# A change to a kernel

A Trainium2 kernel in raw Bass. Each change is traced through the code before it is run; then its result is given, and at the end why.

## The inputs

From the reference program:

~~~python
kernel_name = 'mk_macaron_d2_jaxref_r8_3e36d1'
~~~

The reference program's inputs, by name, type and shape:

~~~text
L0_attn_x: float32 [8, 256, 128]
L0_attn_Wqkv: float32 [384, 128]
L0_attn_Wout: float32 [128, 128]
L0_attn_bout: float32 [128]
L0_ffn_gate_w: float32 [128, 8]
L0_ffn_w1: float32 [8, 128, 512]
L0_ffn_w2: float32 [8, 512, 128]
L1_attn_W_q: float32 [128, 128]
L1_attn_b_q: float32 [128]
L1_attn_W_k: float32 [128, 128]
L1_attn_b_k: float32 [128]
L1_attn_W_v: float32 [128, 128]
L1_attn_b_v: float32 [128]
L1_attn_W_o: float32 [128, 128]
L1_attn_b_o: float32 [128]
L1_attn_rel_k_table: float32 [5, 8]
L1_attn_rel_v_table: float32 [5, 8]
L1_ffn_gate_W: float32 [8, 128]
L1_ffn_w1_e: float32 [8, 128, 512]
L1_ffn_w3_e: float32 [8, 128, 512]
L1_ffn_w2_e: float32 [8, 512, 128]
L1_ffn_w1_s: float32 [8, 128, 64]
L1_ffn_w3_s: float32 [8, 128, 64]
L1_ffn_w2_s: float32 [8, 64, 128]
~~~

## The kernel

This version passes the check below. Parts that the changes do not touch are left out, as marked.

~~~python
from contextlib import ExitStack
import numpy as np
import concourse.bass as bass
from concourse import mybir
FP32 = mybir.dt.float32
BF16 = mybir.dt.bfloat16
FP32R = mybir.dt.float32r
I32 = mybir.dt.int32
U32 = mybir.dt.uint32
ALU = mybir.AluOpType
ACT = mybir.ActivationFunctionType
AX = mybir.AxisListType
P = 128
B, S, D = 8, 256, 128
# ... lines 15 to 38 left out
CAP = 2 * S // E
# ... lines 40 to 77 left out
        views, at = {}, 0
# ... lines 79 to 96 left out
class Landed:
    def __init__(self, net, name, many):
        self.sem, self.base = net.shared(name)
        net.counts[name] = self.base + 16 * many
    def at(self, n):
        return self.base + 16 * n
class Chain:
    def __init__(self, eng, sem, base=0):
        self.eng, self.sem, self.base, self.n = eng, sem, base, 0
    def __call__(self, ins):
        ins.then_inc(self.sem, 1)
        self.n += 1
        return self.base + self.n
    def then_wait(self, ins):
        self.eng.wait_ge(self.sem, self(ins))
class Tally:
    def __init__(self, net, name, per, turns=B):
        self.sem, self.base = net.shared(name)
        self.new = self.base == 0
        self.per = per
        net.counts[name] = self.base + turns * per
    def prime(self, eng):
        if self.new:
            eng.sem_inc(self.sem, 1)
    def at(self, n, k):
        return n * self.per + (self.base + k + 1)
class Spread:
    def __init__(self, net, name):
        self.net = net
# ... lines 126 to 132 left out
        net, v = self.net, self.net.nc.vector
# ... lines 134 to 144 left out
        at = slice(g * GROUP, (g + 1) * GROUP)
        v.tensor_scalar_add(net.vareps[:, at], net.mv[:, at, 1], EPS).then_inc(self.var_ready, 1)
    def gpsimd(self, pool, groups=range(T // GROUP)):
        net = self.net
# ... lines 149 to 155 left out
class Front:
    def __init__(self, net, name, gate_w, normed, early):
        self.net, self.gate_w, self.normed, self.early = net, gate_w, normed, early
# ... lines 159 to 165 left out
        self.exps = Tally(net, "front_exps", 1, 1)
# ... lines 167 to 191 left out
        net = self.net
# ... lines 193 to 199 left out
        net, nc = self.net, self.net.nc
# ... lines 201 to 204 left out
        net, at = self.net, self.columns(g)
# ... lines 206 to 214 left out
        net = self.net
        return net.nc.tensor.matmul(net.bank[7][:, t * E:(t + 1) * E], net.xnT[:, t * P:(t + 1) * P], self.gate_w,
                                    start=True, stop=True)
    def vector(self, dve, chain, unit):
        net, v = self.net, self.net.nc.vector
# ... lines 220 to 243 left out
        dve.wait_ge(self.exps.sem, self.exps.at(0, 1))
# ... lines 245 to 251 left out
        net, nc = self.net, self.net.nc
# ... lines 253 to 257 left out
    def exponentials(self, act):
        net = self.net
        act.wait_ge(self.logit.sem, self.logit.at(0, 1))
        net.nc.scalar.activation(net.prob[:, :, :], net.logit[:, :, :], ACT.Exp).then_inc(self.exps.sem, 1)
    def turn(self, pe, g):
        net = self.net
# ... lines 264 to 283 left out
    at = slice(t, t + 1)
    return ops.tensor_scalar(dst, net.x[:, at, :].rearrange("p a d -> p (a d)"), net.mv[:, at, 0],
                                       net.rstd[:, at], ALU.subtract, ALU.mult)
class ExpertChoice:
    def __init__(self, net, name, gate_w, w1, w2, loaded, weights=None, attention=None):
        self.net, self.gate_w, self.w1, self.w2, self.weights = net, gate_w, w1, w2, weights
        self.before = net.ready
# ... lines 291 to 299 left out
        self.exps = Tally(net, "choice_exps", 1, HALVES)
# ... lines 301 to 307 left out
        pairs = B // 2
        self.prepared = Tally(net, "choice_prepared", 4, pairs)
        self.split_steps = Tally(net, "choice_split_steps", 12, pairs)
        self.gathered = Tally(net, "choice_gathered", 2, pairs)
        self.xgT = Tally(net, "choice_xgT", 2, pairs)
        self.bcast = Tally(net, "choice_bcast", E // 2, pairs)
        self.spread = Tally(net, "choice_spread", E // 2, pairs)
        self.up = Tally(net, "choice_up", E, pairs)
        self.hidden = Tally(net, "choice_hidden", E, pairs)
        self.down = Tally(net, "choice_down", E, pairs)
        self.ycopied = Tally(net, "choice_ycopied", E, pairs)
        self.combined = Tally(net, "choice_combined", E, pairs)
        self.summed = Tally(net, "choice_summed", E, pairs)
        self.added = Tally(net, "choice_added", 2, pairs)
        net.ready = (self.added.sem, self.added.at(pairs, 0))
# ... lines 323 to 339 left out
        net, v, at = self.net, self.net.nc.vector, self.tiles_of(h)
# ... lines 341 to 346 left out
    def probabilities(self, dve, h):
        net, v, at, chain = self.net, self.net.nc.vector, self.tiles_of(h), self.chains[h]
        dve.wait_ge(self.exps.sem, self.exps.at(h, 1))
# ... lines 350 to 356 left out
        net, v = self.net, self.net.nc.vector
# ... lines 358 to 360 left out
        net, v, chain = self.net, self.net.nc.vector, self.chains[h]
# ... lines 362 to 366 left out
        net, v, chain = self.net, self.net.nc.vector, self.chains[h]
# ... lines 368 to 374 left out
    def gates_and_positions(self, dve, h):
        net, v, at = self.net, self.net.nc.vector, self.tiles_of(h)
        dve.wait_ge(self.turned.sem, self.turned.at(h, 1))
        for k, dst in enumerate((net.gate, net.pos)):
# ... lines 379 to 382 left out
    def prime_vector(self, dve):
        for t in (self.xn, self.logit, self.router_steps, self.picked, self.routed, self.prepared,
                  self.spread, self.summed, self.added):
            t.prime(dve)
    def vector(self, dve):
        net, v = self.net, self.net.nc.vector
# ... lines 389 to 484 left out
        net, g = self.net, self.net.nc.gpsimd
# ... lines 486 to 520 left out
    def exponentials(self, act, h):
        at = self.tiles_of(h)
        act.wait_ge(self.logit.sem, self.logit.at(h, 1))
        self.net.nc.scalar.activation(self.net.prob[:, at, :], self.net.logit[:, at, :], ACT.Exp
                                      ).then_inc(self.exps.sem, 1)
    def prime_scalar(self, act):
        for t in (self.xnT, self.exps, self.xgT, self.hidden, self.ycopied):
            t.prime(act)
    def scalar(self, act):
        net, nc = self.net, self.net.nc
# ... lines 531 to 572 left out
        net = self.net
# ... lines 574 to 581 left out
        net = self.net
# ... lines 583 to 589 left out
        net = self.net
# ... lines 591 to 596 left out
    def turn_choice(self, pe, h):
        net = self.net
        pe.wait_ge(self.picked.sem, self.picked.at(h, 1))
        for k, src in enumerate((net.gateT, net.posT)):
# ... lines 601 to 604 left out
    def prime_tensor(self, pe):
        for t in (self.xnT_psum, self.logits, self.probT_psum, self.turned, self.gathered, self.bcast,
                  self.up, self.down, self.combined):
            t.prime(pe)
    def tensor(self, pe):
        net, nc, mm = self.net, self.net.nc, self.net.nc.tensor.matmul
# ... lines 611 to 697 left out
    net.shared_upper = net.late_rounded[:, net.choice_at + CHOICE_WORDS - 2 * F:]
    net.rowsels = v["row_selectors"].rearrange("r (i m) -> r i m", i=2)
    net.posTb = [v["pick_number_T_bf16"][:, h * S:(h + 1) * S] for h in range(HALVES)]
    net.posT = v["pick_number_T"]
    front = net.kv2[:, :, :, :, :].rearrange("p a b c d -> p (a b c d)"), net.xnT
    net.half_normed = [f[:, 0:HALF * D].rearrange("p (t d) -> p t d", t=HALF) for f in front]
    net.half_xnT = [f[:, HALF * D:2 * HALF * D] for f in front]
    net.probT, net.leftT, net.gateT = v["prob_T"], v["left_T"], v["gate_T"]
    net.pos = v["pick_number"].rearrange("p (t e) -> p t e", e=E)
    net.y = v["pick_results"].rearrange("p (a d) -> p a d", a=2)
    net.xnq = net.prod2[:, :, :, :].rearrange("p a b d -> p (a b) d")
    net.pick = net.xnT_upper.rearrange("p (q e k) -> p q e k", q=4, e=E)
    parts = net.xnT_lower[:, 0:2 * 4 * D].rearrange("p (i q d) -> p i q d", i=2, q=4)
    net.xnq_upper, net.xnq_lower = parts[:, 0], parts[:, 1]
    third = net.choice_at // 3
    net.back = net.late[:, third:2 * third].rearrange("p (a k) -> p a k", a=4)
    net.xgT = net.late[:, 2 * third:3 * third].rearrange("p (e b k) -> p e b k", e=E, b=2)
    net.numbers = net.sb("numbers_row", [P, CAP])
    net.number_col = net.sb("numbers_column", [P, 1])
    net.choice_steps = net.sem("choice_constants_steps")
    net.choice_const = net.sem("choice_constants_ready")
def choice_constants(net, pool):
    g = net.nc.gpsimd
    g.iota(net.numbers[:, :], [[1, CAP]], base=1, channel_multiplier=0, allow_small_or_imprecise_dtypes=True)
    g.memset(net.rowsels[:, :, :], 1.0).then_inc(net.choice_steps, 1)
    g.iota(net.number_col[:, :], [[0, 1]], base=1, channel_multiplier=1,
# ... lines 724 to 729 left out
    for i in range(2):
        part = view[:, i * E:(i + 1) * E, :, :]
        ins = g.affine_select(out=part, in_=part, compare_op=ALU.is_equal, fill=0.0, base=-2 * E * i,
                              pattern=[[-1, E], [-E, 2], [0, CAP]], channel_multiplier=1)
# ... lines 734 to 738 left out
    at = T * D
    net.normed_rows = v["normed"].rearrange("p (t d) -> p t d", t=T)
    net.back_rows = net.late[:, 0:T * TOP * D].rearrange("p (t k d) -> p t k d", t=T, k=TOP)
    after = T * D + 2 * 2 * P
    net.block_rows = net.late[:, after:after + FETCHED * D].rearrange("p (s d) -> p s d", s=FETCHED)
    net.block_T = net.late_rounded[:, at:at + 4 * P].rearrange("p (i s k) -> p i s k", i=2, s=2)
    net.at_row = v["at_row"].rearrange("p (s k) -> p s k", s=RING)
    net.in_block = v["in_block"].rearrange("p (c i b) -> p c i b", c=T * TOP, i=2)
    net.which_block = net.xnT[:, 0:T * TOP * BLOCKS].rearrange("p (c b) -> p c b", c=T * TOP)
    net.results = net.xnT[:, 0:SLOTS * D].rearrange("p (s d) -> p s d", s=SLOTS)
    net.hidden = net.hid[:, 0].rearrange("p (s f) k -> p s (f k)", s=2)
    net.hiddenT = net.hid[:, 1].rearrange("p (s f) k -> p s f k", s=2)
    net.place = net.sb("row_places", [P, T, TOP], U32)
    small = net.v[:, :, :, :].rearrange("p a b d -> p (a b d)")
    net.choice_gate = small[:, 0:32].rearrange("p (t k) -> p t k", k=TOP)
    net.choice_block = small[:, 32:64].rearrange("p (t k) -> p t k", k=TOP)
    net.choice_row = small[:, 64:96].rearrange("p (t k) -> p t k", k=TOP)
    net.choice_parts = small[:, 96:160].bitcast(U32).rearrange("p (i t k) -> p i t k", i=2, k=TOP)
    net.sorted = small[:, 160:160 + 2 * BLOCKS].rearrange("p (i b) -> p i b", i=2)
    net.source = small[:, 240:240 + BLOCKS].bitcast(U32)
    net.empty = small[:, 280:280 + BLOCKS]
    net.target = small[:, 320:320 + BLOCKS].bitcast(U32)
    net.chosen = net.sb("chosen_bf16", [P, T, E], BF16)
    net.blocks = net.sb("blocks_by_expert", [P, E])
    net.block_end = net.sb("block_ends", [P, E])
    net.expert_of = net.sb("expert_of_block", [1, BLOCKS], I32)
    net.before_it = net.sb("tokens_before", [P, P], BF16)
    net.every = net.sb("tokens_all", [P, P], BF16)
    net.resume = net.sb("scan_resume", [P, E, T])
    net.block_sizes = net.sb("block_sizes", [P, T])
    net.block_numbers = net.sb("block_numbers", [P, BLOCKS])
    net.row_numbers = net.sb("row_numbers", [P, P])
    net.choice_number = net.sb("choice_numbers", [P, T, TOP])
    net.token_steps = net.sem("token_constants_steps")
    net.token_const = net.sem("token_constants_ready")
def token_constants(net, pool):
# ... lines 775 to 778 left out
    g.iota(net.block_sizes[:, :], [[P, T]], base=0, channel_multiplier=0, allow_small_or_imprecise_dtypes=True)
    g.iota(net.row_numbers[:, :], [[1, P]], base=0, channel_multiplier=0, allow_small_or_imprecise_dtypes=True)
    g.iota(net.choice_number[:, :, :], [[TOP * P, T], [1, TOP]], base=1, channel_multiplier=TOP,
           allow_small_or_imprecise_dtypes=True)
    g.iota(net.block_numbers[:, :], [[1, BLOCKS]], base=0, channel_multiplier=0,
           allow_small_or_imprecise_dtypes=True).then_inc(net.token_steps, 1)
    pool.wait_ge(net.token_steps, 1)
    g.affine_select(out=net.before_it[:, :], in_=net.before_it[:, :], compare_op=ALU.is_ge, fill=0.0, base=-1,
                    pattern=[[1, P]], channel_multiplier=-1)
# ... lines 788 to 790 left out
        self.net, self.whole, self.lower_parts, self.uppers, self.loaded = net, whole, lower, uppers, loaded
# ... lines 792 to 802 left out
class TokenChoice:
    def __init__(self, net, name, gate_w, w2, weights, expert=None):
        self.net, self.w2, self.weights = net, w2, weights
        self.before = net.ready
# ... lines 807 to 814 left out
        self.units = lead + [("routed", b) for b in range(BLOCKS)] + [("shared", t) for t in range(lead_units, T)]
        n = len(self.units)
# ... lines 817 to 840 left out
        net.ready = (self.added.sem, self.added.at(1, 0))
    def group_done(self, g):
        return self.added.sem, self.added.at(0, (3, 5, 7, 8)[g])
    def sync(self, sp):
        net = self.net
        rows = self.token_rows.rearrange("(t p) d -> p t d", p=P)
        for g, landed in enumerate(self.stored):
# ... lines 848 to 850 left out
        for slot, landed in enumerate(self.returned):
            sp.wait_ge(landed.sem, landed.at(len(range(slot, BLOCKS, SLOTS))))
        results = self.result_rows.rearrange("(t p k) d -> p t (k d)", p=P, k=TOP)
        for g, landed in enumerate(self.back):
# ... lines 855 to 857 left out
    def prime_vector(self, dve):
        for t in (self.front.xn, self.front.lower, self.front.logit, self.router_steps, self.selected, self.placed,
                  self.experts, self.gated, self.out, self.rows_lower, self.at_row, self.indexed, self.added):
            t.prime(dve)
    def vector(self, dve):
        net, v = self.net, self.net.nc.vector
# ... lines 864 to 878 left out
        def out(i):
            kind, n = self.units[i]
# ... lines 881 to 891 left out
        def step(i):
            if i + 1 < len(self.units):
# ... lines 894 to 921 left out
        for i in range(late + 8, len(self.units) + 1):
# ... lines 923 to 933 left out
        net, at = self.net, slice(g * GROUP, (g + 1) * GROUP)
# ... lines 935 to 1002 left out
    def block_experts(self, dve, chain):
        net, v = self.net, self.net.nc.vector
        after = net.accb[0:1, :, :].rearrange("p a d -> p (a d)")[:, 0:BLOCKS * E].rearrange("p (n e) -> p n e", e=E)
        chain.then_wait(v.tensor_tensor(after, net.block_numbers[0:1, :].unsqueeze(2).to_broadcast([1, BLOCKS, E]),
                                        net.block_end[0:1, :].unsqueeze(1).to_broadcast([1, BLOCKS, E]), ALU.is_ge))
# ... lines 1008 to 1045 left out
    def prime_scalar(self, act):
        for t in (self.front.xnT, self.front.exps, self.act, self.hidT, self.rows_upper):
            t.prime(act)
    def scalar(self, act):
# ... lines 1050 to 1068 left out
        for i in range(len(self.units) + 1):
            if i >= 1:
                hidden_T(i - 1)
            if i + 1 < len(self.units):
# ... lines 1073 to 1080 left out
    def prime_tensor(self, pe):
        for t in (self.front.xnT_psum, self.front.logits, self.counted, self.up, self.turned, self.down, self.rowsT,
                  self.moved):
            t.prime(pe)
    def tensor(self, pe):
# ... lines 1086 to 1100 left out
        def halves(w, i):
            kind, n = self.units[i]
# ... lines 1103 to 1107 left out
        def up(i):
            kind, n = self.units[i]
            pe.wait_ge(self.gated.sem, self.gated.at(0, max(i - 1, 0)))
            if kind == "shared":
                pe.wait_ge(*self.front.lower_ready(n // GROUP))
                high, low = (part[:, n * P:(n + 1) * P] for part in (net.xnT_upper, net.xnT_lower))
# ... lines 1114 to 1130 left out
            pe.wait_ge(self.rows_lower.sem, self.rows_lower.at(0, b))
            nc.tensor.transpose(net.bank[7][:, 0:P], net.block_rows[:, slot, :],
                                net.ident[:, :]).then_inc(self.rowsT.sem, 1)
        def turn_hidden(i):
            pe.wait_ge(self.gated.sem, self.gated.at(0, i + 1))
            pe.wait_ge(self.hidT.sem, self.hidT.at(0, i))
            for f in range(FT):
                ins = nc.tensor.transpose(net.bank[4][:, f * P:(f + 1) * P],
                                          net.hidden[:, i % 2, f * P:(f + 1) * P], net.ident[:, :])
            ins.then_inc(self.turned.sem, 1)
        def down(i):
            kind, n = self.units[i]
            pe.wait_ge(self.hidT.sem, self.hidT.at(0, i + 1))
            pe.wait_ge(self.out.sem, self.out.at(0, max(i - 1, 0)))
            for f in range(FT):
                if kind == "shared":
                    w2 = self.w2[:, E, f, :]
                else:
                    w2 = self.w2[:, :, :, :].rearrange("p e f d -> p (e f d)")[:, bass.ds(expert[i] + f * D, D)]
                ins = mm(net.bank[5 + i % 2][:, 0:D], net.hiddenT[:, i % 2, f, :], w2, start=(f == 0),
                         stop=(f == FT - 1))
            ins.then_inc(self.down.sem, 1)
        def move(c):
            if c % RING == 0:
                pe.wait_ge(self.placed.sem, self.placed.at(0, c // RING + 1))
                pe.wait_ge(self.at_row.sem, self.at_row.at(0, c // RING + 1))
            mm(net.bank[7][:, 3 * P:3 * P + 2 * BLOCKS], net.at_row[:, c % RING, :],
               net.in_block[:, c, :, :].rearrange("p i b -> p (i b)"), start=(c == 0),
               stop=(c == T * TOP - 1)).then_inc(self.moved.sem, 1)
        up(0)
        for i in range(len(self.units) + 1):
            if i + 1 < len(self.units):
                up(i + 1)
            if i == self.late + 1:
                count()
            if self.front.early and i == 0:
                self.front.turn(pe, T // GROUP - 1)
            if self.front.early and i == 1:
                self.front.group_logits(pe, T // GROUP - 1)
            ahead = i + 2 - self.first_block
            if 0 <= ahead < BLOCKS:
                read_expert(ahead)
                turn_rows(ahead)
            if i >= 1:
                down(i - 1)
            if i < len(self.units):
                turn_hidden(i)
            r = i - 4 - self.late
            if 0 <= r < T * TOP // RING:
                for c in range(r * RING, (r + 1) * RING):
                    move(c)
VS = 32
ST = 32
CH = P // ST
SHIFT = slice(3 * HD, 3 * HD + 2)
CODE = 5
MASKED = slice(3 * HD + 2, 3 * HD + 2 + CODE)
SCALE = float(HD) ** -0.5
class Attention:
    def __init__(self, net, name, rel, w):
        self.net, self.name, self.rel, self.w = net, name, rel, w
        self.before = net.ready
        self.follow = None
        self.pairs = ((0, 0), (1, 0), (1, 1)) if rel else ((0, 0), (1, 1))
        self.units = [(qt, kt, u) for qt, kt in self.pairs for u in range(2)]
        nu = len(self.units)
        self.units_first = sum(1 for qt, _, _ in self.units if qt == 0)
        self.spread = Spread(net, name)
        self.xn = Tally(net, "attn_xn", 1)
        self.xnT_psum = Tally(net, "attn_xnT_psum", 1)
        self.xnT = Tally(net, "attn_xnT", 1)
        self.proj = Tally(net, "attn_proj", 2)
        self.proj_read = Tally(net, "attn_proj_read", 2)
        self.stacks = Tally(net, "attn_stacks", 1)
        self.stackT = Tally(net, "attn_stackT", 4)
        self.stackTm = Tally(net, "attn_stackTm", 2)
        self.qkT = Tally(net, "attn_qkT", 4)
        self.a_scored = Tally(net, "attn_a_scored", nu)
        self.amax = Tally(net, "attn_amax", nu)
        self.mparts = Tally(net, "attn_mparts", 1)
# ... lines 1211 to 1216 stand in the diff
        self.attended = Tally(net, "attn_attended", 2)
        self.oT_psum = Tally(net, "attn_oT_psum", 1)
        self.oT = Tally(net, "attn_oT", 1)
        self.y = Tally(net, "attn_y", 1)
        self.added = Tally(net, "attn_added", 1)
        self.biased = Tally(net, "attn_biased", 1)
        self.front_steps = Tally(net, "attn_front_steps", 11 if rel else 2)
        self.max_steps = Tally(net, "attn_max_steps", 5 if rel else 3)
        self.back_steps = Tally(net, "attn_back_steps", 9 if rel else 5)
        self.vready = Tally(net, "attn_vready", 1)
        self.pvT = Tally(net, "attn_pvT", 2)
        self.pv_tokens = Tally(net, "attn_pv_tokens", 2)
        net.ready = (self.added.sem, self.added.at(B, 0))
    def permute(self, copy, dst, src, back=False):
        if self.rel:
            return copy(dst[:, 0:S], src[:, 0:S])
        for tt in range(TPB):
            runs = ((slice(tt * P, tt * P + 120), slice(tt * 120, tt * 120 + 120)),
                    (slice(tt * P + 120, tt * P + 128), slice(240 + tt, 255 + tt, 2)))
            for patched, natural in runs:
                to, fro = (natural, patched) if back else (patched, natural)
                ins = copy(dst[:, to], src[:, fro])
        return ins
    def turns(self, eng, first, step):
        first()
        for n in range(B):
            step(n, n % 2, n + 1 < B, n + 2 < B)
    def prime_vector(self, dve):
        for t in (self.xn, self.proj_read, self.stacks, self.amax, self.mparts, self.special, self.attended,
                  self.added, self.vready, self.front_steps, self.max_steps, self.back_steps):
            t.prime(dve)
    def vector(self, dve):
        net, v = self.net, self.net.nc.vector
        if self.before:
            dve.wait_ge(*self.before)
        self.spread.vector(dve, 0)
        if self.rel:
            corner_mask(net, dve)
        self.spread.wait(dve, 0)
        def normalise(n):
            dve.wait_ge(self.xnT_psum.sem, self.xnT_psum.at(n, 0))
            for tt in range(TPB):
                t = n * TPB + tt
                at = slice(t, t + 1) if isinstance(t, int) else bass.ds(t, 1)
                ins = v.tensor_scalar(net.xn[:, tt, :], net.x[:, at, :].rearrange("p a d -> p (a d)"),
                                      net.mv[:, at, 0], net.rstd[:, at], ALU.subtract, ALU.mult)
            ins.then_inc(self.xn.sem, 1)
        def project(n, b, tt, chain):
            if self.rel:
                dve.wait_ge(self.proj.sem, self.proj.at(n, tt + 1))
                main, shifted = net.bank[4], net.bank[5]
                two = lambda c: c.rearrange("p (i d) -> p i d", i=2)
                chain(v.tensor_tensor(net.qk[:, :, tt, :], two(main[:, 0:2 * D]), two(net.add_far[:, 0:2 * D]), ALU.add))
                chain(v.tensor_tensor(net.v[:, b, tt, :], main[:, 2 * D:3 * D], net.add_far[:, 2 * D:3 * D], ALU.add))
                chain(v.tensor_tensor(net.kv2[:, b, tt, 0, :], main[:, D:3 * D], net.add_self[:, :], ALU.add))
                v.tensor_tensor(net.kv2[:, b, tt, 1, :], shifted[:, 0:2 * D], net.add_prev[:, :],
                                ALU.add).then_inc(self.proj_read.sem, 1)
        def split(n, b, chain, between=lambda: None, then=lambda: None):
            dve.wait_ge(self.proj_read.sem, self.proj_read.at(n, 2))
            heads = lambda c: c.rearrange("p t (h d) -> p (t h) d", d=HD)
            slots = lambda c: c.rearrange("p t h (s d) -> p (t h) s d", d=HD)
            q, k = heads(net.qk[:, 0]), heads(net.qk[:, 1])
            qs, ks = (slots(c[:, :, :, 0:3 * HD]) for c in (net.qs_rounded[:, b], net.ks_rounded))
            twice = [P, TPB * H, 2, HD]
            chain(v.tensor_copy(qs[:, :, 0:2, :], q.unsqueeze(2).to_broadcast(twice)))
            chain.then_wait(v.tensor_copy(ks[:, :, 0:3:2, :], k.unsqueeze(2).to_broadcast(twice)))
            between()
            v.memset(net.qs[:, b, :, :, SHIFT].rearrange("p t h s -> p (t h) s"), 0.0)
            v.tensor_tensor(qs[:, :, 2, :], q, qs[:, :, 0, :], ALU.subtract)
            v.tensor_tensor(ks[:, :, 1, :], k, ks[:, :, 0, :], ALU.subtract).then_inc(self.stacks.sem, 1)
            then()
        def special_scores(n, b, chain):
            if not self.rel:
                return
            sp = net.sp[:, b]
            for tt in range(TPB):
                ins = v.tensor_tensor(net.prod[:, tt, :, :], net.kv2[:, b, tt, :, 0:D],
                                      net.qk[:, 0, tt, :].unsqueeze(1).to_broadcast([P, 2, D]), ALU.mult)
            chain.then_wait(ins)
            chain.then_wait(v.reduce_sum(
# ... lines 1297 to 1299 left out
        def special_values(n, b, chain):
            sp = net.sp[:, b]
            dve.wait_ge(self.pspecial.sem, self.pspecial.at(n, 1))
            if self.rel:
# ... lines 1304 to 1313 left out
        def largest(n, a):
            qt, kt, u = self.units[a]
            dve.wait_ge(self.a_scored.sem, self.a_scored.at(n, a + 1))
            out = net.mx[:, int(kt != qt), qt, :].rearrange("p (c r) -> p r c", r=CH)[:, 2 * u:2 * u + 2, :]
            v.reduce_max(out, net.scores[:, 0].rearrange("p r (c k) -> p r c k", c=CH), AX.X).then_inc(self.amax.sem, 1)
        def maximum(n, b, chain):
            dve.wait_ge(self.amax.sem, self.amax.at(n, len(self.units)))
            m = net.mx[:, 0, :, :]
            sp = net.sp[:, b]
            if self.rel:
# ... lines 1324 to 1332 left out
            if self.rel:
# ... lines 1334 to 1337 left out
        def finish(n, qt, chain):
            dve.wait_ge(self.pv_tokens.sem, self.pv_tokens.at(n, qt + 1))
            pv = net.bank[6 + qt].rearrange("p (r c s) -> p c r s", r=CH, s=VS)
            den = net.den[:, qt, :]
            chain.then_wait(v.tensor_tensor(den.rearrange("p (c r) -> p c r", r=CH), pv[:, :, :, HD],
                                            net.spsum[:, qt, :].rearrange("p (c r) -> p c r", r=CH), ALU.add))
            chain.then_wait(v.reciprocal(den, den))
            heads = lambda rows: rows.rearrange("p (c r d) -> p c r d", r=CH, d=HD)
            o = heads(net.att[:, qt, :])
            src = pv[:, :, :, 0:HD]
            if self.rel:
                chain.then_wait(v.tensor_tensor(o, src, heads(net.prod2[:, qt, 0, :]), ALU.add))
                src = o
            share = den.rearrange("p (c r) -> p c r", r=CH).unsqueeze(3).to_broadcast([P, CH, CH, HD])
# ... lines 1352 to 1363 left out
            else:
                dve.wait_ge(self.pv.sem, self.pv.at(n, 0))
                ins = v.tensor_copy(net.vaug[:, :, :, 0:HD],
                                    net.v[:, b].rearrange("p t (h d) -> p t h d", d=HD))
            ins.then_inc(self.vready.sem, 1)
        def chain_of(tally, n):
            return Chain(dve, tally.sem, tally.at(n, 0))
        def first():
            normalise(0)
            front = chain_of(self.front_steps, 0)
            dve.wait_ge(net.att_const, 1)
            for tt in range(TPB):
                project(0, 0, tt, front)
            split(0, 0, front)
            normalise(1)
            special_scores(0, 0, front)
            assert front.n == self.front_steps.per, front.n
            for g in range(1, T // GROUP):
                self.spread.vector(dve, g)
            self.spread.wait(dve, T // GROUP - 1)
            project_and_maximise(0, 0)
            values(0, 0)
        def project_and_maximise(n, b, with_max=True, with_front=True, then=lambda: None, late=lambda: None):
            most = len(self.units)
            if with_front:
                front = chain_of(self.front_steps, n + 1)
            maxima = iter(range(most))
            def some(many):
                for _ in range(many if with_max else 0):
                    largest(n, next(maxima))
            some(1)
            late()
            if with_front:
                project(n + 1, 1 - b, 0, front)
            some(1)
            if with_front:
                project(n + 1, 1 - b, 1, front)
                split(n + 1, 1 - b, front, lambda: some(1), lambda: some(int(most > 4)))
                some(1)
                special_scores(n + 1, 1 - b, front)
                assert front.n == self.front_steps.per, front.n
            for a in maxima if with_max else ():
                largest(n, a)
            then()
            if with_max:
                longest = chain_of(self.max_steps, n)
                maximum(n, b, longest)
                assert longest.n == self.max_steps.per, longest.n
        def step(n, b, with_max, with_front):
            back = chain_of(self.back_steps, n)
            if with_front:
                normalise(n + 2)
            special_values(n, b, back)
            if self.follow and n in (B - 4, B - 3):
                k = n - (B - 4)
                dve.wait_ge(self.added.sem, self.added.at(2 * k + 1, 1))
                self.follow.statistics(dve, 0, k)
            if self.follow and n == B - 1:
                self.follow.largest_logits(dve, 0)
                self.follow.probabilities(dve, 0)
                self.follow.probabilities_turned(dve, 0)
                self.follow.best_eight(dve, 0, range(0, 3))
            late = (lambda: None) if isinstance(n, int) and n == 0 else (lambda: add(n - 1))
            def then():
                if self.follow and n == B - 1:
                    self.follow.best_eight(dve, 0, range(3, 6))
                finish(n, 0, back)
                if self.follow and n == B - 1:
                    self.follow.best_eight(dve, 0, range(6, 7))
            project_and_maximise(n + 1, 1 - b, with_max, with_front, then, late)
            if with_max:
                values(n + 1, 1 - b)
            finish(n, 1, back)
            assert back.n == self.back_steps.per, back.n
            if self.follow and n == B - 1:
                self.follow.best_eight(dve, 0, range(7, 8))
                self.follow.positions(dve, 0)
            if not with_max:
                add(n)
        self.turns(dve, first, step)
# ... lines 1444 to 1449 stand in the diff
            if self.follow and n == B - 1:
                self.follow.group_front(pool, 0, 0)
            xt = net.x[:, n * TPB:(n + 1) * TPB, :]
# ... lines 1453 to 1458 stand in the diff
    def prime_scalar(self, act):
        for t in (self.xnT, self.qkT, self.qTb, self.exps, self.pspecial, self.pvT, self.oT):
            t.prime(act)
    def scalar(self, act):
        net, nc = self.net, self.net.nc
        def normed(n):
            act.wait_ge(self.xnT_psum.sem, self.xnT_psum.at(n, 1))
            self.permute(nc.scalar.copy, net.xnTb[:, 1:1 + S], net.bank[4][:, 0:S]).then_inc(self.xnT.sem, 1)
        def stacked(n, b, groups):
            for g in groups:
                dst = (net.qT[:, 0], net.kT[:, b, 0], net.qT[:, 1], net.kT[:, b, 1])[g]
                act.wait_ge(self.stackT.sem, self.stackT.at(n, g + 1))
                nc.scalar.copy(dst.rearrange("p j t -> p (j t)"), net.bank[4 + g % 2]).then_inc(self.qkT.sem, 1)
        def projected(n, b, tt):
            act.wait_ge(self.proj.sem, self.proj.at(n, tt + 1))
            if tt == 0 and n:
                act.wait_ge(self.stacks.sem, self.stacks.at(n - 1, 1))
            if tt == 0 and n >= 2:
                act.wait_ge(self.vready.sem, self.vready.at(n - 2, 1))
            main = net.bank[4]
            nc.scalar.copy(net.qk[:, :, tt, :], main[:, 0:2 * D].rearrange("p (i d) -> p i d", i=2))
            nc.scalar.copy(net.v[:, b, tt, :], main[:, 2 * D:3 * D]).then_inc(self.proj_read.sem, 1)
        def shifted_queries(n):
            for tt in range(TPB):
                act.wait_ge(self.stackTm.sem, self.stackTm.at(n, tt + 1))
                nc.scalar.copy(net.qTm[:, tt].rearrange("p j t -> p (j t)"), net.bank[6 + tt]
                               ).then_inc(self.qTb.sem, 1)
        def special(n, b):
            act.wait_ge(self.special.sem, self.special.at(n, 1))
            sp = net.sp[:, b] if self.rel else net.sp[:, b, :, 0, :]
            nc.scalar.activation(sp, sp, ACT.Exp).then_inc(self.pspecial.sem, 1)
        def exponentials(n, after_first=lambda: None):
            for i in range(len(self.units)):
                act.wait_ge(self.b_scored.sem, self.b_scored.at(n, i + 1))
                act.wait_ge(self.pv.sem, self.pv.at(n, max(i - 1, 0)))
                nc.scalar.activation(net.pT[:, i % 2, :, :], net.scores[:, 1], ACT.Exp).then_inc(self.exps.sem, 1)
                if i == 0:
                    after_first()
                if i == self.units_first:
                    by_head(n, 0)
                if self.follow and n == B - 2 and i < 2:
                    self.follow.copy_group(act, 0, i)
            by_head(n, 1)
        def by_head(n, qt):
            act.wait_ge(self.pv.sem, self.pv.at(n, (self.units_first, len(self.units))[qt]))
            nc.scalar.copy(net.pvT[:, qt, :], net.bank[6 + qt]).then_inc(self.pvT.sem, 1)
        def turned(n):
            act.wait_ge(self.oT_psum.sem, self.oT_psum.at(n, 1))
            self.permute(nc.scalar.copy, net.oT[:, :], net.bank[5][:, S:2 * S], back=True).then_inc(self.oT.sem, 1)
        def project(n, b):
            for tt in range(0 if self.rel else TPB):
                projected(n, b, tt)
        def first():
            for n in range(2):
                normed(n)
                project(n, n)
                stacked(n, n, range(4))
        def step(n, b, with_max, with_front):
            special(n, b)
            if self.follow and n == B - 1:
                self.follow.exponentials(act, 0)
            shifted_queries(n)
            if not (isinstance(n, int) and n == 0):
                turned(n - 1)
            if with_front:
                normed(n + 2)
            exponentials(n, (lambda: project(n + 2, b)) if with_front else (lambda: None))
            if with_front:
                stacked(n + 2, b, range(4))
            if not with_max:
                turned(n)
        self.turns(act, first, step)
    def prime_tensor(self, pe):
        for t in (self.xnT_psum, self.proj, self.stackT, self.stackTm, self.a_scored, self.b_scored, self.pv,
                  self.pv_tokens, self.oT_psum, self.y):
            t.prime(pe)
    def tensor(self, pe):
        net, nc, mm = self.net, self.net.nc, self.net.nc.tensor.matmul
        w = self.w
        nu = len(self.units)
        pe.wait_ge(net.att_const, 1)
        pe.wait_ge(*w["loaded"])
        def score(slot, left, right, u, mask):
            for r in range(2 if mask is not None else 0):
                mm(net.scores[:, slot, r, :], net.identb[:, :], mask.unsqueeze(1).to_broadcast([P, CH, P]), start=True,
                   stop=False, skip_group_check=True)
            for c in range(CH):
                for r in range(2):
                    rows = slice(ST * (2 * u + r), ST * (2 * u + r + 1))
                    ins = mm(net.scores[:, slot, r, c * P:(c + 1) * P], left[rows, c, :], right[rows, c, :],
                             start=mask is None, stop=(mask is None or c == CH - 1), skip_group_check=True)
            return ins
        def turn_normed(n):
            pe.wait_ge(self.xn.sem, self.xn.at(n, 1))
            pe.wait_ge(self.qkT.sem, self.qkT.at(n, 0))
            for tt in range(TPB):
                ins = nc.tensor.transpose(net.bank[4][:, tt * P:(tt + 1) * P], net.xn[:, tt, :], net.ident[:, :])
            ins.then_inc(self.xnT_psum.sem, 1)
        def project(n, tt):
            pe.wait_ge(self.xnT.sem, self.xnT.at(n, 1))
            pe.wait_ge(self.proj_read.sem, self.proj_read.at(n, tt))
            ins = mm(net.bank[4][:, 0:3 * D], net.xnTb[:, 1 + tt * P:1 + (tt + 1) * P], w["qkv"],
                     start=True, stop=True)
            if self.rel:
                if tt == 0 and not (isinstance(n, int) and n < 3):
                    pe.wait_ge(self.added.sem, self.added.at(n - 3, 1))
                ins = mm(net.bank[5][:, 0:2 * D], net.xnTb[:, tt * P:(tt + 1) * P], w["qkv"][:, D:3 * D],
                         start=True, stop=True)
            ins.then_inc(self.proj.sem, 1)
        def turn_stack(src, bank):
            for j in range(H // CH):
                ins = nc.tensor.transpose(bank[:, j * P:(j + 1) * P],
                                          src[:, CH * j:CH * (j + 1), :].rearrange("p h s -> p (h s)"), net.ident[:, :])
            return ins
        def stacks(n, b, groups):
            for g in groups:
                if g == 0:
                    pe.wait_ge(self.stacks.sem, self.stacks.at(n, 1))
                    pe.wait_ge(self.proj_read.sem, self.proj_read.at(n, 2))
                if g == 1 and not (isinstance(n, int) and n < 3):
                    pe.wait_ge(self.added.sem, self.added.at(n - 3, 1))
                if g >= 2:
                    pe.wait_ge(self.qkT.sem, self.qkT.at(n, g - 1))
                src = (net.qs[:, b, 0], net.ks[:, 0], net.qs[:, b, 1], net.ks[:, 1])[g]
                turn_stack(src, net.bank[4 + g % 2]).then_inc(self.stackT.sem, 1)
        def query_scores(n, b, a):
            qt, kt, u = self.units[a]
            if a == 0:
                pe.wait_ge(self.qkT.sem, self.qkT.at(n, 4))
            pe.wait_ge(self.amax.sem, self.amax.at(n, a))
            score(0, net.qT[:, qt], net.kT[:, b, kt], u, w["mask"] if kt == qt else None).then_inc(self.a_scored.sem, 1)
        def key_scores(n, b, i):
            qt, kt, u = self.units[i]
# ... lines 1592 to 1598 stand in the diff
            for tt in range(TPB):
                turn_stack(net.qs[:, b, tt], net.bank[6 + tt]).then_inc(self.stackTm.sem, 1)
        def values(n, b, i):
            qt, kt, u = self.units[i]
# ... lines 1603 to 1608 stand in the diff
                    ins = mm(net.bank[6 + qt][VS * c:VS * (c + 1), r * P:(r + 1) * P], net.vaug[:, kt, CH * c + r, :],
                             net.pT[:, i % 2, r % 2, c * P:(c + 1) * P], start=(first and r == 0),
                             stop=(kt == qt and r == CH - 1), skip_group_check=True)
            ins.then_inc(self.pv.sem, 1)
        def by_token(n, qt):
            pe.wait_ge(self.pvT.sem, self.pvT.at(n, qt + 1))
            for c in range(H // 4):
                ins = nc.tensor.transpose(net.bank[6 + qt][:, c * P:(c + 1) * P], net.pvT[:, qt, c * P:(c + 1) * P],
                                          net.ident[:, :])
            ins.then_inc(self.pv_tokens.sem, 1)
        def turn_attended(n):
            pe.wait_ge(self.attended.sem, self.attended.at(n, 2))
            if not (isinstance(n, int) and n + 2 >= B):
                pe.wait_ge(self.qkT.sem, self.qkT.at(n + 2, 4))
            for tt in range(TPB):
                ins = nc.tensor.transpose(net.bank[5][:, S + tt * P:S + (tt + 1) * P], net.att[:, tt, :],
                                          net.ident[:, :])
            ins.then_inc(self.oT_psum.sem, 1)
        def output(n):
            pe.wait_ge(self.oT.sem, self.oT.at(n, 1))
            for tt in range(TPB):
                y = net.bank[5][:, S + tt * D:S + (tt + 1) * D]
                ins = mm(y, net.oT[:, tt * P:(tt + 1) * P], w["out"], start=True, stop=True)
            ins.then_inc(self.y.sem, 1)
        def first():
            turn_normed(0)
            project(0, 0)
            project(0, 1)
            stacks(0, 0, range(4))
            turn_normed(1)
            for a in range(nu):
                query_scores(0, 0, a)
                if a < TPB:
                    project(1, a)
            stacks(1, 1, range(4))
            shifted_queries(0, 0)
        def step(n, b, with_max, with_front):
            if with_max:
                query_scores(n + 1, 1 - b, 0)
            if with_front:
                turn_normed(n + 2)
            if self.follow and n == B - 1:
                self.follow.turn_probabilities(pe, 0)
            key_scores(n, b, 0)
            if self.follow and n == B - 2:
                self.follow.turn_group(pe, 0, 0)
            if not (isinstance(n, int) and n == 0):
                output(n - 1)
            if with_front:
                project(n + 2, 0)
            if with_max:
                query_scores(n + 1, 1 - b, 1)
            if with_front:
                project(n + 2, 1)
            for i in range(nu):
                if i + 1 < nu:
                    key_scores(n, b, i + 1)
                values(n, b, i)
                if with_max and i + 2 < nu:
                    query_scores(n + 1, 1 - b, i + 2)
                if self.follow and n == B - 2 and i == 0:
                    pe.wait_ge(self.added.sem, self.added.at(n - 1, 1))
                    self.follow.turn_group(pe, 0, 1)
                if i == self.units_first:
                    by_token(n, 0)
            if with_front:
                stacks(n + 2, b, (0, 1))
            by_token(n, 1)
            if with_front:
                stacks(n + 2, b, (2, 3))
            if self.follow and n == B - 2:
                self.follow.router_logits(pe, 0)
            if with_max:
                shifted_queries(n + 1, 1 - b)
            turn_attended(n)
            if not with_max:
                output(n)
            if self.follow and n == B - 1:
                self.follow.turn_choice(pe, 0)
        self.turns(pe, first, step)
def attention_buffers(net):
# ... lines 1690 to 1709 left out
    stacks = TPB * (H // CH) * P
    net.late, net.late_rounded = net.sb_twice("stacks_and_choice", [P, 3 * stacks + CHOICE_WORDS])
    net.qTm = net.late_rounded[:, 0:stacks].rearrange("p (t u k) -> p t u k", t=TPB, k=P)
    net.kT = net.late_rounded[:, stacks:3 * stacks].rearrange("p (b t u k) -> p b t u k", b=2, t=TPB, k=P)
    net.choice_at = 3 * stacks
    net.pT = net.xnT[:, :].rearrange("p (a b k) -> p a b k", a=2, b=2)
# ... lines 1716 to 1735 left out
def attention_constants(net, block_gpsimd):
# ... lines 1737 to 1746 left out
    for i, (base, sign) in enumerate(((-2, 1), (-2, -1))):
        g.affine_select(out=net.causal[:, i, :], in_=net.causal[:, i, :], compare_op=ALU.is_ge, fill=NEG,
                        base=base, pattern=[[-sign, P]], channel_multiplier=sign)
    g.affine_select(out=net.first_row[:, :], in_=net.first_row[:, :], compare_op=ALU.is_ge, fill=NEG, base=-1,
                    pattern=[[0, 1]], channel_multiplier=1)
    g.affine_select(out=net.short_row[:, :], in_=net.short_row[:, :], compare_op=ALU.is_ge, fill=NEG, base=-120,
                    pattern=[[0, 1]], channel_multiplier=1)
    g.affine_select(out=net.last_row[:, :], in_=net.last_row[:, :], compare_op=ALU.is_equal, fill=0.0, base=1 - P,
                    pattern=[[0, 1]], channel_multiplier=1)
    whole = net.member[:, 0:120].rearrange("p (b i r) -> p b i r", b=3, r=2)
    g.affine_select(out=whole, in_=whole, compare_op=ALU.is_equal, fill=0.0, base=0,
                    pattern=[[-2, 3], [0, 20], [-1, 2]], channel_multiplier=1)
    chain.then_wait(g.affine_select(out=net.member[:, 120:128], in_=net.member[:, 120:128], compare_op=ALU.is_equal,
                                    fill=0.0, base=-6, pattern=[[0, 8]], channel_multiplier=1))
# ... lines 1761 to 1799 left out
def build(nc, x, l0_qkv, l0_out, l0_bout, l1_q, l1_k, l1_v, l1_bq, l1_bk, l1_bv, l1_out, l1_bout, rel_k, rel_v,
          l0_gate, l0_w1, l0_w2, l1_gate, l1_w1, l1_w3, l1_w2, l1_s1, l1_s3, l1_s2, out, stages=range(6)):
    with ExitStack() as ctx:
# ... lines 1803 to 1825 left out
        patched = dict(qkv=net.wqkv0[:, :], out=l0_wout[:, :], bias=l0_bias[:, :], loaded=(att_loaded, 4 * 16),
                       mask=None, maskT=None)
        causal = dict(qkv=net.wqkv1[:, :], out=l1_wout[:, :], bias=l1_bias[:, :], loaded=(att_loaded, 4 * 16),
                      mask=net.causal[:, 0, :], maskT=net.causal[:, 1, :])
# ... lines 1830 to 1846 left out
        def _(sp):
            for g, loaded in enumerate(net.xload):
# ... lines 1849 to 1857 left out
            for i, w in enumerate((l1_q, l1_k, l1_v)):
                sp.dma_start(net.wqkv1[:, i * D:(i + 1) * D], w).then_inc(net.biases, 16)
            for i, b in enumerate((l1_bq, l1_bk, l1_bv)):
                sp.dma_start(net.bias[:, i * D:(i + 1) * D], row(b).to_broadcast([P, D])).then_inc(net.biases, 16)
            for i, t in enumerate((rel_k, rel_v)):
# ... lines 1863 to 1878 left out
            for g, stored in enumerate(stores):
# ... lines 1880 to 1885 left out
        def _(pool):
# ... lines 1887 to 1889 left out
            nc.gpsimd.affine_select(out=net.ident[:, :], in_=net.ident[:, :], compare_op=ALU.is_equal, fill=0.0,
                                    base=0, pattern=[[-1, P]], channel_multiplier=1).then_inc(net.const, 1)
            pool.wait_ge(net.const, 3)
            nc.gpsimd.tensor_copy(net.identb[:, :], net.ident[:, :]).then_inc(net.const, 1)
            made[0].split_steps.prime(pool)
# ... lines 1895 to 1905 left out
        def _(dve):
# ... lines 1907 to 1913 left out
        def _(act):
# ... lines 1915 to 1919 left out
        def _(pe):
# ... lines 1921 to 1946 left out
~~~

## The check

Each version is built for the chip and then run in the instruction-level simulator with its race detector on. The run must end, and the outputs must be finite and agree with the reference within bounds. A version can fail by a data race, a semaphore race, a deadlock, NaN or inf, wrong values, a read of memory that it has not written, or a refusal by the build. The simulator fills memory that was never written with NaN and refuses most reads of bytes that still belong to an earlier tile.

## Change 1, to the kernel above

~~~diff
--- before.py
+++ after.py
@@ -1211,6 +1211,7 @@
         self.qTb = Tally(net, "attn_qTb", 2)
         self.b_scored = Tally(net, "attn_b_scored", nu)
         self.exps = Tally(net, "attn_exps", nu)
+        self.masked = Tally(net, "attn_masked", sum(2 for qt, kt in self.pairs if qt == kt)) if rel else None
         self.pv = Tally(net, "attn_pv", nu)
         self.special = Tally(net, "attn_special", 1)
         self.pspecial = Tally(net, "attn_pspecial", 1)
@@ -1444,6 +1445,8 @@
     def gpsimd(self, pool):
         net, g = self.net, self.net.nc.gpsimd
         self.biased.prime(pool)
+        if self.rel:
+            self.masked.prime(pool)
         self.spread.gpsimd(pool)
         pool.wait_ge(*self.w["loaded"])
         for n in range(B):
@@ -1453,6 +1456,13 @@
             pool.wait_ge(self.xn.sem, self.xn.at(n, 1))
             g.tensor_tensor(xt, xt, self.w["bias"].unsqueeze(1).to_broadcast([P, TPB, D]),
                             ALU.add).then_inc(self.biased.sem, 1)
+            for i, (qt, kt, u) in enumerate(self.units if self.rel else ()):
+                if qt == kt:
+                    pool.wait_ge(self.exps.sem, self.exps.at(n, i + 1))
+                    part = net.pT[:, i % 2, :, :].rearrange("p r (c q) -> p (r c) q", c=CH)
+                    g.affine_select(out=part, in_=part, compare_op=ALU.is_ge, fill=0.0, base=-2,
+                                    pattern=[[0, 2 * CH], [1, P]],
+                                    channel_multiplier=-1).then_inc(self.masked.sem, 1)
         if self.follow:
             self.follow.group_front(pool, 0, 1)
             pool.wait_ge(self.stacks.sem, self.stacks.at(B - 1, 1))
@@ -1592,7 +1602,7 @@
             if i == 0:
                 pe.wait_ge(self.qTb.sem, self.qTb.at(n, 2))
             pe.wait_ge(self.exps.sem, self.exps.at(n, i))
-            score(1, net.kT[:, b, kt], net.qTm[:, qt], u, w["maskT"] if kt == qt else None).then_inc(self.b_scored.sem, 1)
+            score(1, net.kT[:, b, kt], net.qTm[:, qt], u, None).then_inc(self.b_scored.sem, 1)
         def shifted_queries(n, b):
             pe.wait_ge(self.mparts.sem, self.mparts.at(n, 1))
             pe.wait_ge(self.attended.sem, self.attended.at(n, 0))
@@ -1603,6 +1613,8 @@
             if i == 0:
                 pe.wait_ge(self.vready.sem, self.vready.at(n, 1))
             pe.wait_ge(self.exps.sem, self.exps.at(n, i + 1))
+            if self.rel and qt == kt:
+                pe.wait_ge(self.masked.sem, self.masked.at(n, sum(1 for q, k, _ in self.units[:i + 1] if q == k)))
             first = all(t != qt for t, _, _ in self.units[:i])
             for r in range(2 * u, 2 * u + 2):
                 for c in range(CH):
~~~

### Trace

1. The hunks in order.
 - `__init__`: new Tally `attn_masked`, only when `rel`; per = 2 for each pair with qt == kt, so 4, over B = 8 turns. Otherwise None.
 - `gpsimd` start: `self.masked.prime(pool)` when `rel`.
 - `gpsimd` loop: after the `biased` add, for diagonal units, a wait on `attn_exps`, an in-place `affine_select` on `net.pT[:, i % 2]` (SBUF), +1 on `attn_masked`.
 - `key_scores`: the `maskT` operand becomes None; this touches `net.scores[:, 1]` (two PSUM banks).
 - `values`: TensorE also waits on `attn_masked` for diagonal units.

2. Who loses a mask? `patched` has `maskT=None` already, and its pairs (0,0),(1,1) are the non-rel form. The causal dictionary carries `maskT=net.causal[:, 1, :]`; the three pairs (0,0),(1,0),(1,1) under `rel` are the causal form. The line joining `rel` to `causal` is left out, but `project` adds far, self and previous terms only for `rel`, which matches `rel_k, rel_v` and the base of -2. The non-rel stage therefore sees no change in its scores.

3. Is the predicate the same? The old transposed mask used i = 1, base -2, sign -1: pattern `[[1, P]]`, channel multiplier -1, keeping 0 where q - p - 2 >= 0 and NEG elsewhere. The new select has base -2, pattern `[[0, 8],[1, 128]]`, multiplier -1: keep where q - p - 2 >= 0, else 0.0. At p = 0, q = 1 the value is -1, filled; at q = 2 it is 0, kept. In `score(1, ...)` the left operand is `kT`, so partitions are keys, and the free axis is queries. The two agree.

4. Does the view match? `net.pT` is `xnT` split p (a b k) with a = 2, b = 2. The activation writes `net.pT[:, i % 2, :, :]` from two banks of 512, and `values` reads `[:, i % 2, r % 2, c * P:(c + 1) * P]`. Splitting 512 into c = 4, q = 128 and merging r with c gives [128, 8, 128] at a uniform step of 128. The pattern counts 8 and 128 fit. It is an SBUF tensor, so GpSimd may touch it; PSUM would be forbidden, and `scores` is not touched. Input and output are the same view with the same dtype. The dtype declaration of `xnT` is left out.

5. Does `score` still work with mask None on a diagonal unit? Now `start=True` on each 128-column matmul. The Trainium skill's PSUM page says such a start clears written bits over the bank, not data. Every column piece is a single matmul with no later accumulation, so cleared bits of a neighbour do no harm. Row tiles 2u and 2u+1 go to r = 0 and r = 1, different banks. Unit u = 1 follows only after `self.exps.at(n, i)`, so unit 0's matmuls have been read out before another row tile writes the same banks.

6. Semaphore values for `attn_masked`, base 0. Prime gives 1. Diagonal i are 0, 1, 4, 5. For n = 0 the selects bring it to 2, 3, 4, 5. The TensorE waits are at(0,1) = 2, at(0,2) = 3, at(0,3) = 4, at(0,4) = 5. For n = 3, at(3,1) = 14, reached by 1 + 12 + 1. Last: at(7,4) = 33 = 1 + 32. Every increment comes from the Pool queue. The prime stands before all selects, and thresholds are monotone, so no other engine can meet them.

7. Read before write, or write after read, on pT? Select i waits for `exps.at(n, i + 1)`, whose increment is attached to the activation writing that slot. Values i waits for select i. The activation for i = 2, reusing slot 0, waits `pv.at(n, 1)`, so values 0 is done, hence select 0 too. For i = 5, slot 1, it waits `pv.at(n, 4)`, covering unit 3. At the next turn i = 0 and i = 1 wait `pv.at(n + 1, 0)`, all six units done, including selects 4 and 5. At stage end, the last pv depends on the last select, so anything ordered after pv is ordered after Pool. Each Q7 core serves its own sixteen partitions and the select is in place. The neighbouring Pool add works on `net.x`, other bytes.

8. Can Pool now stall something it must supply? Pool at turn n: wait xn(n), add, biased, then wait for exps(n, 1), (n, 2), (n, 5), (n, 6). `biased(n + 1)` comes after these. Its consumer is `add(n + 1)`, called as `late` in VectorE's step n + 2 or at the end, after `finish(n + 1, ...)`. Exps(n, 6) needs nothing from add(n + 1): of `added`, `project` waits on `added.at(n - 3, 1)` only, and turn n calls it with n + 2, so that is add(n - 1). `add(n - 1)` needs biased(n - 1), issued before the selects of n - 1. No cycle.

9. The follow path: at n = 6 TensorE does `self.follow.turn_group(pe, 0, 0)` before `key_scores(n, b, 1)`, while Pool runs `group_front(pool, 0, 0)` at n = 7. With selects in turn 6 Pool would wait on exps(6, 2) and never reach it: a deadlock if the rel attention had a follower. The methods used on `follow` (`best_eight`, `positions`, `turn_choice`) are those of `ExpertChoice`, which takes an `attention` argument and uses the l0 shape of weights. `TokenChoice` has no such argument and has shared weights like l1. So the follower belongs to the layer 0, non-rel attention, where the new loop is empty. The assignment itself is left out.

10. TensorE, VectorE and ScalarE around a select: key_scores(i + 1) precedes values(i), and exps(i + 1) needs only `pv` through i - 1, already possible. TensorE waiting for masked(i) is met by exps(i), already scored. No wait forms a loop.

11. Is exp safe with no mask? The query-side `mask` remains, so the maximum covers allowed keys and the special scores only. A future key may exceed it, giving exp above 1. Overflow needs a difference near 88 in fp32; rows are normalised, and the scores have SCALE = 8^-0.5 if HD = 8 (3·HD + 7 fits 32). That size is not expected. The select replaces rather than multiplies, and both the values and the ones-column denominator read the filled tile. The (1,0) pair had no `maskT` before either; its corner code in the stacks is untouched.

12. Weighing: the riskiest access is Pool's in-place write to pT between ScalarE and TensorE, closed by the exps wait before it and `pe.wait_ge(self.masked.sem, ...)` after it. The remaining risks are the unseen follow assignment, one more semaphore, and large masked exponents. The forecast is that it runs to the end with matching values.

Verdict before the run: it passes the check (chance of passing: 86 in 100).

### Result

The version passed the check. It also gave the right result on a Trainium2 chip.

## Why change 1 passed

A near version deadlocked:

~~~text
DeadlockException: Deadlock detected!
simulate(): machine quiescent with 62 timeline(s) still parked — deadlock:
  core 0 I-108: parked on SemWait { wait: SyncWait { sync_type: semaphore, id: 183, ant_name: Some("front_xn"), wait_mode: sem_ge_imm, wait_value: Some(3), wait_reg: None }, receive_overhead_ns: 0 }
  core 0 I-12611: parked on SemWait { wait: SyncWait { sync_type: semaphore, id: 167, ant_name: Some("attn_masked"), wait_mode: sem_ge_imm, wait_value: Some(34), wait_reg: None }, receive_overhead_ns: 29 }
[cut]
~~~

From that version to this one:

~~~diff
--- before.py
+++ after.py
@@ -1212,5 +1212,5 @@
         self.b_scored = Tally(net, "attn_b_scored", nu)
         self.exps = Tally(net, "attn_exps", nu)
-        self.masked = Tally(net, "attn_masked", sum(2 for qt, kt in self.pairs if qt == kt))
+        self.masked = Tally(net, "attn_masked", sum(2 for qt, kt in self.pairs if qt == kt)) if rel else None
         self.pv = Tally(net, "attn_pv", nu)
         self.special = Tally(net, "attn_special", 1)
~~~

The easiest thing to break is the starting value of `attn_masked`. `Tally.__init__` takes `self.base` from `net.shared(name)` and reserves `self.base + turns * per`. A Tally therefore counts increments in advance, whether or not they are made.

In the near version the non-rel attention also created one. Its pairs (0,0) and (1,1) give per = 4, so 8 turns reserve 32. However, its `gpsimd` neither primes nor increments `masked`, since both lie behind `self.rel`. The rel attention then started at base 32, and `self.new` was false, so `prime` added nothing there either. Its first TensorE wait was `at(0, 1)` = 32 + 1 + 1 = 34, exactly the `wait_value: Some(34)` on `attn_masked` in the message. The selects never supplied those 32 increments or the prime. The parked `front_xn` wait is likely downstream.

Here `if rel else None` keeps the base at 0, so `prime` gives 1, the first wait is 2 and the last is 33 = 1 + 32. The deciding rule comes from the code. The body of `shared` is left out, but the 34 confirms the carried base.

On the data side, the `exps` wait before each select and the `masked` wait before the matmuls order the writes and reads of `net.pT`.

The trace in hindsight. The forecast was right. Steps 6 and 7 decided it: the counts 2, 14 and 33 recount correctly, and the waits on both sides of the select order `net.pT`. Step 6 took "base 0" without tracing it to `if rel else None`, the very line the near version lacks; step 1 only listed that line. Steps 2 and 9 rested on left-out lines for which attention is causal and which has a follower, and step 9's wait inside `turn_group` is also unprinted. Step 11's size of the masked scores was a guess. The pass settles, for this run, that no such follower deadlock occurs and that the values stay within bounds; the chip run gave the right result too.

To carry over. When a change adds a counter whose base is carried between stages by name, check that every stage that reserves counts also makes all its increments, and that the first of them makes the prime, or that a stage which does not creates no counter at all.
